# Decoder of two layers with relative-position attention and routed experts

A Trainium2 kernel in Tile, and a series of changes to it. Each change is traced through the code, then its result is given.

The kernel keeps eight batches `x[b]` in SBUF and runs a relative-position attention layer, a feed-forward layer, a second attention, and a router that scatters token rows through DRAM to 32 experts. The first attention walks 256 `steps` of (batch, head group, query block, head pair). In each step `products` and `near_keys` build scores for two heads in two PSUM banks `sc` on TensorE, and `weights` reads them on VectorE and exponentiates on ScalarE. `strips` works `AHEAD` = 5 steps in front: its position strips go through DRAM tiles `shift` and come back skewed as windows in `wins`, finished by GpSimd adds. Dependencies on tiles order the engines, pool slots bound the reuse, and the `tc.manual_schedule()` blocks keep the order of the code, with projections and other work hung on steps by `plan`.

## The inputs

The reference program's inputs, by name, type and shape:

~~~text
L0_attn_hidden_states: float32 [8, 512, 256]
L0_attn_attention_mask: float32 [4, 256]
L0_attn_rel_embeddings: float32 [128, 256]
L0_attn_Wq: float32 [256, 256]
L0_attn_bq: float32 [256]
L0_attn_Wk: float32 [256, 256]
L0_attn_bk: float32 [256]
L0_attn_Wv: float32 [256, 256]
L0_attn_bv: float32 [256]
L0_attn_Wo: float32 [256, 256]
L0_attn_bo: float32 [256]
L0_attn_ln_scale: float32 [256]
L0_attn_ln_bias: float32 [256]
L0_ffn_W1: float32 [1024, 256]
L0_ffn_b1: float32 [1024]
L0_ffn_W2: float32 [256, 1024]
L0_ffn_b2: float32 [256]
L0_ffn_scale: float32 []
L1_attn_Wqkv: float32 [768, 256]
L1_attn_bqkv: float32 [768]
L1_attn_Wproj: float32 [256, 256]
L1_attn_bproj: float32 [256]
L1_ffn_router_weight: float32 [32, 256]
L1_ffn_router_bias: float32 [32]
L1_ffn_gate_w: float32 [32, 128, 256]
L1_ffn_up_w: float32 [32, 128, 256]
L1_ffn_down_w: float32 [32, 256, 128]
L1_ffn_shared_gate_w: float32 [256, 256]
L1_ffn_shared_up_w: float32 [256, 256]
L1_ffn_shared_down_w: float32 [256, 256]
~~~

## The kernel

This version passes the check below. Parts that the changes do not touch are left out, as marked.

~~~python
from collections import deque
from contextlib import ExitStack
from functools import partial
import numpy as np
import concourse.bass as bass
import concourse.tile as tile
from concourse import mybir
from concourse._compat import with_exitstack
from concourse.masks import make_identity
F32 = mybir.dt.float32
I32 = mybir.dt.int32
U32 = mybir.dt.uint32
AF = mybir.ActivationFunctionType
ALU = mybir.AluOpType
AX = mybir.AxisListType
PSUM = bass.MemoryType.PSUM
DRAM = bass.MemoryType.DRAM
P = 128
B, S, H = 8, 512, 256
NT = S // P
NK = H // P
NH, HD = 16, 16
NG = 4
NC = NG // 2
W = 256
WIN = 3 * P
NSHIFT = 4
AHEAD = 5
SCALE = 1.0 / float(np.sqrt(np.float32(48.0)))
FF = 1024
NF = FF // P
NE = 32
TOPK = 4
ROUTE_SCALE = 2.5
LOW = -3.0e38
NTOK = B * S
NB = B * NT
NS = NTOK * TOPK // P + NE
TILES = 8
ROW = 264
def _batch_norm_stats(nc, pool, tiles, eps, mhalf):
    n = len(tiles)
    mv = pool.tile([P, n, 2], F32, tag=f"mv{n}", name="mv")
    for i, t in enumerate(tiles):
        st = pool.tile([P, 6], F32, tag="bnst", name="st", bufs=4)
        nc.vector.bn_stats(st, t)
        nc.vector.bn_aggr(mv[:, i, :], st)
    var = pool.tile([P, n], F32, tag=f"var{n}", name="var")
    nc.vector.tensor_scalar(var, mv[:, :, 1], eps, None, ALU.add)
    rstd = pool.tile([P, n], F32, tag=f"rstd{n}", name="rstd")
    nc.gpsimd.tensor_tensor(rstd, var, mhalf[:, :n], ALU.pow)
    return mv, rstd
def _normalize(nc, out, x, mv, rstd, i):
    nc.vector.tensor_scalar(out, x, mv[:, i, 0:1], rstd[:, i : i + 1], ALU.subtract, ALU.mult)
class _Evacuate:
    def __init__(self, nc, pattern="av"):
        self.nc, self.pattern, self.n = nc, pattern, 0
# ... lines 58 to 64 left out
def _transpose_rows(nc, psum, evac, outT, tiles, ident):
    n = len(tiles)
    for k in range(NK):
        pt = psum.tile([P, S], F32, tag="misc", name="pt")
# ... lines 69 to 71 left out
def _l0_attention(nc, tc, a, x, ident, mhalf, carry, prefetch):
    with ExitStack() as ctx:
        pool = lambda name, bufs, **kw: ctx.enter_context(tc.tile_pool(name=name, bufs=bufs, **kw))
# ... lines 75 to 82 left out
        wqk = carry.tile([P, 2, NK, NH, 32], F32, tag="w1", name="wqk")
        wq, wk = wqk[:, 0], wqk[:, 1]
        wv = wp.tile([P, NK, H], F32, tag="wv", name="wv")
        wo = carry.tile([P, NC, H], F32, tag="wo", name="wo")
        posw = carry.tile([P, 2, NG, W], F32, tag="w2", name="pos")
        posc, posp = posw[:, 0], posw[:, 1]
        bias = wp.tile([P, 4, NG], F32, tag="bias", name="bias")
        xns = [carry.tile([P, NT, H], F32, tag=f"xn{n}", name=f"xn{n}") for n in range(3)]
        xnT = carry.tile([P, NK, S], F32, tag="xnT0", name="xnT")
        def load(b):
            nc.sync.dma_start(x[b], a["x"][b].rearrange("(t p) c -> p t c", p=P))
        def misc(name):
            if now < 0:
                return ps_t.tile([P, S], F32, tag="pst", name=name)
            return ps_m.tile([P, S], F32, tag="misc", name=name)
        def busy(n, w):
            idle = misc("idle")
            for _ in range(n):
                nc.tensor.matmul(idle, w[:, :P], w[:, :S], start=True, stop=True)
        def turn(b, k):
            pt = misc("pt")
            for t in range(NT):
# ... lines 105 to 107 left out
        shift = [dram.tile([4 * P, 2 * W], F32, tag=f"shift{n}", name=f"shift{n}") for n in range(NSHIFT)]
        sm, rows = {}, {}
        vs = [wp.tile([P, NT, 2, NH // 2, 2 * HD], F32, tag=f"v{n}", name=f"v{n}") for n in range(2)]
        winc, cleared = [None] * (2 * NT), list(vs)
        for p in range(2):
            for i, width in ((0, S + 2 * P), (1, S + 3 * P)):
                w = wp.tile([P, 2, width], F32, tag=f"winc{i}{p}", name="winc")
                cleared.append(w)
                winc[2 * i + p], winc[2 * (NT - 1 - i) + p] = w[:, :, :S], w[:, :, width - S :]
        def values(b, t):
            pv = misc("pv")
            for k in range(NK):
                nc.tensor.matmul(
                    pv[:, :H], xnT[:, k, t * P : (t + 1) * P], wv[:, k, :], start=k == 0, stop=k == NK - 1
                )
            by_head = lambda w: w.rearrange("p (h d) -> p h d", d=HD)
            for o in range(2):
                s = slice(o * H // 2, (o + 1) * H // 2)
                nc.vector.tensor_tensor(
                    vs[b % 2][:, t, o, :, HD * o : HD * o + HD], by_head(pv[:, s]), by_head(rows["bv"][:, s]), ALU.add
                )
        def projection(b, g):
            pqs = {}
            def half(w, n, scale, part):
                if part == 0:
                    pq = pqs[n] = misc("pq")
                    for k in range(NK):
                        nc.tensor.matmul(
                            pq,
                            w[:, k, 4 * g : 4 * g + 4, :].rearrange("p h e -> p (h e)"),
                            xnT[:, k, :],
                            start=k == 0,
                            stop=k == NK - 1,
                        )
                    return
                if n == 0:
                    sm[b, g] = [sb.tile([P, S], F32, tag=f"sm{m}", name=f"sm{m}") for m in range(4)]
                for m in (n, n + 1):
                    nc.scalar.activation(sm[b, g][m], pqs[n], AF.Identity, bias=bias[:, m, g : g + 1], scale=scale)
            return [partial(half, wq, 0, -SCALE), partial(half, wk, 2, 1.0)]
        first = projection(0, 0)
        with tc.tile_pool(name="a_pos", bufs=1) as pp:
            b_rows = {n: pp.tile([P, NH, 32], F32, tag=n, name=n) for n in ("bq", "bk")}
            relT = pp.tile([P, NK, P], F32, tag="relT", name="relT")
            oh = pp.tile([P, 2, W], F32, tag="oh", name="oh")
            tail = pp.tile([P, 2], F32, tag="tail", name="tail")
# ... lines 154 to 161 left out
            for name in ("bv", "bo", "ln_scale", "ln_bias"):
                rows[name] = (wp if name == "bv" else carry).tile([P, H], F32, tag=name, name=name)
            nc.sync.dma_start(rows["bv"], a["bv"].partition_broadcast(P))
            aside = wp.tile([P, 2, P], F32, tag="aside", name="aside")
            nc.sync.dma_start(aside[:, 0, :], a["later"])
            nc.sync.dma_start(aside[:, 1, :], a["earlier"])
            zeros = pp.tile([P, 8 * W], F32, tag="zeros", name="zeros")
# ... lines 169 to 176 left out
            def normalized(pool, b):
                stats = []
                def measure(t):
                    stats.append(_batch_norm_stats(nc, pool, [x[b][:, i, :] for i in (t, t + 1)], 1e-5, mhalf))
                def norm(t):
                    for i in range(2):
                        _normalize(nc, xns[b % 3][:, t + i, :], x[b][:, t + i, :], *stats[t // 2], i)
                return [partial(f, t) for f in (measure, norm) for t in (0, 2)]
# ... lines 185 to 194 left out
            pk = pp.tile([P, NH, 32], F32, tag="pk", name="pk")
            ends = []
            def products():
                for (w, name), e0 in (((wq, "bq"), HD), ((wk, "bk"), HD + 2)):
                    for n, f in enumerate(ends):
                        e = e0 + n
                        for part in (w[:, 0], w[:, 1], b_rows[name]):
                            prod = pp.tile([P, NH, HD], F32, tag="prod", name="prod", bufs=4)
                            nc.gpsimd.tensor_tensor(prod, part[:, :, :HD], f, ALU.mult)
                            nc.vector.tensor_reduce(
                                part[:, :, e : e + 1].rearrange("p h e -> p (h e)"), prod, AX.X, ALU.add
                            )
                            yield
            pb = ps_m.tile([P, S], F32, tag="misc", name="pb")
            def bias_columns(n, name, e):
                row = pp.tile([P, NH, 32], F32, tag=f"row{n}", name=f"row{n}")
                nc.scalar.copy(row, b_rows[name])
                nc.gpsimd.memset(row[:, :, e : e + 1], 1.0)
                for g in range(NG):
                    c = NG * n + g
                    nc.tensor.matmul(
                        pb[:, c : c + 1],
                        row[:, 4 * g : 4 * g + 4, :].rearrange("p h e -> p (h e)"),
                        ident[:, 0:1],
                        start=True,
                        stop=True,
                    )
            with tc.manual_schedule():
# ... lines 223 to 227 left out
                for n, c in enumerate((P - 1, 0)):
                    f = pp.tile([P, NH, HD], F32, tag=f"end{n}", name=f"end{n}")
# ... lines 230 to 239 left out
                for g in range(NG):
                    for t, dst in ((0, posc), (1, posp)):
                        pe = ps_a.tile([P, S], F32, tag="psa", name="pe")
# ... lines 243 to 250 left out
                for _ in range(3):
                    next(some)
                turn(0, 0)
                turn(0, 1)
                values(0, 0)
                values(0, 1)
                bias_columns(0, "bq", HD + 2)
                bias_columns(1, "bq", HD + 3)
                for _ in some:
                    pass
                values(0, 2)
                values(0, 3)
                first[0](0)
                bias_columns(2, "bk", HD)
                bias_columns(3, "bk", HD + 1)
                first[1](0)
                flat = bias.rearrange("p n g -> p (n g)")
                nc.vector.tensor_scalar(flat[:, : 2 * NG], pb[:, : 2 * NG], -SCALE, None, ALU.mult)
                nc.vector.tensor_copy(flat[:, 2 * NG :], pb[:, 2 * NG : 4 * NG])
                for w in cleared[3:]:
                    nc.vector.memset(w, 0.0)
        sb = pool("a_sb", 2)
        ctx_ps = ps_c.tile([P, S], F32, tag="ctx", name="ctx_ps")
        def near(i):
            lo, hi = max(0, i - 1), min(NT, i + 2)
            return lo, hi, (lo - i + 1) * P, (hi - i + 1) * P
        steps = [(b, g, i, p) for b in range(B) for g in range(NG) for i in range(NT) for p in range(2)]
        wins, totals = {}, {}
        reads, adds = [], []
        cns = {b: [] for b in range(B)}
        rest = []
        def project(b, g):
            def whole(f):
                f(0)
                f(1)
            return [partial(whole, f) for f in projection(b, g)]
        def heads(p):
            return [slice(32 * r, 32 * r + 32) for r in (2 * p, 2 * p + 1)]
        def strips(u, between=None):
            b, g, i, p = steps[u]
            s = sm[b, g]
            pas = [ps_a.tile([P, S], F32, tag="psa", name="pa") for j in range(2)]
            for t, (src, pos) in enumerate(((s[0], posc), (s[2], posp))):
                for pa, rs in zip(pas, heads(p)):
                    nc.tensor.matmul(
                        pa[:, t * W : (t + 1) * W], src[rs, i * P : (i + 1) * P], pos[rs, g, :], start=True, stop=True
                    )
                if t == 0 and between is not None:
                    between()
            st = sb.tile([P, 4, W], F32, tag="strip", name="strip", bufs=3)
            for j in range(2):
                nc.scalar.copy(st[:, 2 * j : 2 * j + 2, :].rearrange("p t w -> p (t w)"), pas[j])
            own = sb.tile([P, 2, 2, P], F32, tag="own", name="own", bufs=3)
            nc.gpsimd.tensor_tensor(
                own,
                aside.unsqueeze(2).to_broadcast([P, 2, 2, P]),
                st[:, :, W - 1 : W].rearrange("p (j t) o -> p t j o", t=2).to_broadcast([P, 2, 2, P]),
                ALU.mult,
            )
            d = shift[u % NSHIFT]
            nc.sync.dma_start(
                bass.AP(d.tensor, d.offset + P + 1, [[2 * W, P], [2 * W * P, 4], [1, W - 1]]), st[:, :, : W - 1]
            )
            wc = winc[u % (2 * NT)]
            wk_ = sb.tile([P, 2, WIN], F32, tag="winp", name="winp", bufs=8)
            def read():
                lo, hi, c0, c1 = near(i)
                for t, dst in ((1, wk_[:, :, c0:c1]), (0, wc[:, :, lo * P : hi * P])):
                    nc.sync.dma_start(
                        dst,
                        bass.AP(
                            d.tensor,
                            d.offset + t * 2 * W * P + P + c0,
                            [[2 * W - 1, P], [4 * W * P, 2], [1, c1 - c0]],
                        ),
                    )
            def add():
                for t, dst in ((1, wk_[:, :, P : 2 * P]), (0, wc[:, :, i * P : (i + 1) * P])):
                    nc.gpsimd.tensor_tensor(dst, dst, own[:, t], ALU.add)
            reads.append(read)
            adds.append(add)
            if len(reads) > 1:
                reads.pop(0)()
            if len(adds) > 2:
                adds.pop(0)()
            wins[u] = wc, wk_
        def products(n):
            b, g, i, p = steps[n]
            s = sm[b, g]
            scs = [ps_s.tile([P, S], F32, tag="pss", name="sc") for j in range(2)]
            cut = i * P
            def part(side_, c0, c1):
                for sc, rs in zip(scs, heads(p)):
                    nc.tensor.matmul(
                        sc[:, c0:c1], s[side_][rs, cut : cut + P], s[2 + side_][rs, c0:c1], start=c0 == 0, stop=False,
                        skip_group_check=True,
                    )
            parts = [partial(part, side_, c0, c1) for side_, c0, c1 in ((0, 0, cut), (1, cut, S)) if c0 < c1]
            return scs, parts
        def near_keys(n, j, sc):
            i = steps[n][2]
            lo, hi, c0, c1 = near(i)
            for m in range(lo, hi):
                nc.tensor.matmul(
                    sc[:, m * P : (m + 1) * P],
                    wins[n + 2 * (m - i)][1][:, j, (i - m + 1) * P : (i - m + 2) * P],
                    ident,
                    start=False,
                    stop=m == hi - 1,
                    is_transpose=True,
                    skip_group_check=True,
                )
        def weights(n, j, sc):
            b, g, i, p = steps[n]
            e = sb.tile([P, S], F32, tag="e", name="e", bufs=4)
            low = sb.tile([P, 1], F32, tag="low", name="low", bufs=6)
            nc.vector.tensor_tensor_reduce(e, sc, wins[n][0][:, j, :], 1.0, -LOW, ALU.add, ALU.min, low)
            r = 2 * p + j
            r = 2 * r + g % 2
            nc.scalar.activation(e, e, AF.Exp, bias=low, scale=-1.0, accum_out=totals[b, g // 2][:, i, r : r + 1])
            return e
        def turned(es):
            banks = [ps_t.tile([P, S], F32, tag="pst", name="et_ps") for _ in range(2)]
            for j, e in enumerate(es):
                for m in range(NT):
                    for f, bank in enumerate(banks):
                        rs, c = slice(64 * f, 64 * f + 64), (j * NT + m) * 64
                        nc.tensor.transpose(bank[:, c : c + 64], e[rs, m * P : (m + 1) * P], ident[rs, rs])
            et = sb.tile([P, 2, 2, NT, 64], F32, tag="et", name="et", bufs=4)
            for f, bank in enumerate(banks):
                nc.vector.tensor_copy(et[:, f].rearrange("p j m q -> p (j m q)"), bank)
            return [et[:, :, j] for j in range(2)]
        def weigh(n, ets, part):
# ... lines 384 to 397 left out
            c = carry.tile([P, S], F32, tag="cn", name="cn", bufs=2)
            nc.scalar.copy(c, ctx_ps)
            rec = sb.tile([P, NT, 8], F32, tag="rec", name="rec")
            nc.vector.reciprocal(rec, totals.pop((b, g // 2)))
            wide = sb.tile([P, NT, P], F32, tag="wide", name="wide", bufs=1)
# ... lines 403 to 406 left out
        def divide(b, c, wide):
            spread = ps_m.tile([P, S], F32, tag="misc", name="spread")
# ... lines 409 to 412 left out
        def finish(b):
            xn = xns[b % 3]
            stats = []
            def out(t, bank, pool):
                po = bank("po")
                for g in range(NC):
                    nc.tensor.matmul(
                        po[:, :H], cns[b][g][:, t * P : (t + 1) * P], wo[:, g, :], start=g == 0, stop=g == NC - 1
                    )
                nc.vector.tensor_tensor(xn[:, t, :], xn[:, t, :], po[:, :H], ALU.add)
                nc.gpsimd.tensor_tensor(xn[:, t, :], xn[:, t, :], rows["bo"], ALU.add)
            def measure(t, bank, pool):
                stats.append(_batch_norm_stats(nc, pool, [xn[:, i, :] for i in (t, t + 1)], 1e-7, mhalf))
            def norm(first, bank, pool):
                for t in (first, first + 1):
                    _normalize(nc, xn[:, t, :], xn[:, t, :], *stats[first // 2], t - first)
                    nc.gpsimd.tensor_tensor(xn[:, t, :], xn[:, t, :], rows["ln_scale"], ALU.mult)
                    nc.gpsimd.tensor_tensor(xn[:, t, :], xn[:, t, :], rows["ln_bias"], ALU.add)
                    nc.gpsimd.tensor_tensor(x[b][:, t, :], x[b][:, t, :], xn[:, t, :], ALU.add)
            return [*[partial(out, t) for t in range(NT)], *[partial(f, t) for f in (measure, norm) for t in (0, 2)]]
        plan, quotients = {}, {b: deque() for b in range(B)}
        def slot(steps, fs):
            for n, f in zip(steps, fs):
                plan.setdefault(n, []).append(f)
        for b in range(B):
            n = 8 * NG * b
            for g in range(1, NG):
                slot((n + 8 * g - 8, n + 8 * g - 7), project(b, g))
            slot((n + 21, n + 35), [lambda b=b: quotients[b].popleft()()] * 2)
            done = finish(b)
            if b + 1 == B:
                rest.extend(done)
                continue
            slot((n + 36, n + 37, n + 38, n + 39, n + 40, n + 41, n + 48, n + 49), [partial(f, misc, sb) for f in done])
            slot((n + 24, n + 25), project(b + 1, 0))
            slot(range(n + 26, n + 30), [partial(values, b + 1, t) for t in range(NT)])
            slot((n + 20, n + 22), [partial(turn, b + 1, k) for k in range(NK)])
            slot((n - 8, n - 7, n, n + 1) if b else (0, 1, 8, 9), normalized(sb, b + 1))
        with tc.manual_schedule():
            for f in first:
                f(1)
            for u in range(AHEAD):
# ... lines 455 to 457 left out
                if u < AHEAD - 1:
                    busy(1, posc[:, 0:2].rearrange("p g w -> p (g w)"))
            es, ets = None, deque()
            for now in range(len(steps) + 3):
                n = now
                if n < len(steps):
                    b, g, i, p = steps[n]
                    if (i, p) == (0, 0):
                        if g % 2 == 0:
                            totals[b, g // 2] = sb.tile([P, NT, 8], F32, tag="totals", name="totals", bufs=2)
                    scs, parts = products(n)
                    parts.pop(0)()
                    more = parts.pop() if parts else None
                    if n + AHEAD < len(steps):
                        strips(n + AHEAD, more)
                    else:
                        if more is not None:
                            more()
                        for todo in (reads, adds):
                            if todo:
                                todo.pop(0)()
                    new = []
                    for j in range(2):
                        near_keys(n, j, scs[j])
                        new.append(weights(n, j, scs[j]))
                if n <= len(steps):
                    if es:
                        ets.extend(turned(es))
                    es = new
                if n % 2 and len(ets) >= 4:
                    four = [ets.popleft() for _ in range(4)]
                    weigh(n - 3, four, 0)
                elif n % 2 == 0 and n >= 4:
                    weigh(n - 4, four, 1)
                for f in plan.pop(n, ()):
# ... lines 493 to 499 left out
class _FFN:
    def __init__(self, nc, tc, a, x, ident, mhalf, carry, dram, rows):
# ... lines 502 to 504 left out
        self.b1 = carry.tile([P, NF], F32, tag="b1", name="b1")
        self.b2 = carry.tile([P, H], F32, tag="b2", name="b2")
        self.scale = carry.tile([P, 1], F32, tag="scale", name="scale")
        self.token_rows = [dram.tile([16, H], F32, tag=f"token_rows{n}", name=f"token_rows{n}") for n in range(2)]
        self.xn, self.xnT, self.stats, self.w = {}, {}, {}, {}
    def constants(self, *_):
        nc, a = self.nc, self.a
        nc.sync.dma_start(self.b1, a["b1_col"])
        nc.sync.dma_start(self.b2, a["b2"].partition_broadcast(P))
        nc.sync.dma_start(self.scale, a["lora_scale"].partition_broadcast(P))
    def load(self, *_):
        nc, a = self.nc, self.a
        self.w1 = self.carry.tile([P, NK, FF], F32, tag="w1", name="w1")
        nc.sync.dma_start(self.w1, a["w1T"].rearrange("(k p) m -> p k m", p=P))
    def load2(self, *_):
        nc, a = self.nc, self.a
        self.w2 = self.carry.tile([P, NF, H], F32, tag="w2", name="w2")
        nc.sync.dma_start(self.w2, a["w2T"].rearrange("(k p) m -> p k m", p=P))
    def prefetch(self):
# ... lines 524 to 532 left out
        }
    def measure(self, b, bank, pool):
        self.stats[b] = _batch_norm_stats(
            self.nc, pool, [self.x[b][:, t, :] for t in range(NT)], 1e-5, self.mhalf
        )
    def norm(self, b, bank, pool):
        nc = self.nc
        xn = self.xn[b] = (pool if b else self.carry).tile([P, NT, H], F32, tag="xn" if b else "xn0", name="xn")
# ... lines 541 to 544 left out
    def even_rows(self, b, half, pool, tag):
        even = pool.tile([P, 4, H], F32, tag=tag, name="even")
        rows = self.token_rows[b % 2].rearrange("(i two) c -> two i c", two=2)[0]
        self.nc.sync.dma_start(even, rows[4 * half : 4 * half + 4].partition_broadcast(P))
        return even
    def spread_first(self, *_):
        self.first = self.even_rows(0, 0, self.carry, "xn2")
    def spread(self, b, pool):
        even = [self.even_rows(b, 0, pool, "even0") if b else self.first, self.even_rows(b, 1, pool, "even1")]
        w1 = pool.tile([P, NK, FF], F32, tag="w1b", name="w1b")
        w2 = pool.tile([P, NF, H], F32, tag="w2b", name="w2b")
        self.w[b] = even, w1, w2
    def turn(self, b, k, bank, pool):
        nc = self.nc
        if k == 0:
            self.xnT[b] = (pool if b else self.carry).tile([P, NK, S], F32, tag="xnT" if b else "xnT0", name="xnT")
# ... lines 561 to 565 left out
        if k == NK - 1:
            self.odd = self.carry.tile([P, NK, 8], F32, tag="odd", name="odd", bufs=2)
# ... lines 568 to 587 left out
    def run(self, rest, after):
        nc, tc, x, rows = self.nc, self.tc, self.x, self.rows
        with ExitStack() as ctx:
            pool = lambda name, bufs, **kw: ctx.enter_context(tc.tile_pool(name=name, bufs=bufs, **kw))
# ... lines 592 to 597 left out
            def bank(name):
                return ps_m.tile([P, S], F32, tag="misc", name=name)
            empty = wp.tile([P, ROW], F32, tag="empty", name="empty")
            spare = wp.tile([P, NS], I32, tag="spare", name="spare")
            def hidden(b, f):
                ph = ps_h.tile([P, S], F32, tag="psh", name="ph")
# ... lines 604 to 608 left out
            def output(b, t):
                po = ps_o.tile([P, S], F32, tag="pso", name="po")
# ... lines 611 to 615 left out
            def fill(n):
                part = slice(n * NS // B, (n + 1) * NS // B)
                to = rows.rearrange("(s p) c -> p s c", p=P)[:, part]
                filled.append(nc.sync.dma_start(to, empty.unsqueeze(1).to_broadcast([P, NS // B, ROW])))
# ... lines 620 to 626 left out
            with tc.manual_schedule():
# ... lines 628 to 632 left out
                for b in range(B):
                    hT = sb.tile([P, NF, S], F32, tag="hT", name="hT")
# ... lines 635 to 668 left out
def _halves(x, u):
    h, p = divmod(u, B // 2)
    return [x[2 * p + r][:, 2 * h + t, :] for r in range(2) for t in range(2)]
class _L1Inputs:
    def __init__(self, nc, tc, a, x, mhalf, wp):
        self.nc, self.tc, self.a, self.x, self.mhalf, self.wp = nc, tc, a, x, mhalf, wp
        self.stats, self.xl = {}, {}
    def load(self):
        nc, a, wp = self.nc, self.a, self.wp
        self.wqkv = wp.tile([P, NK, 3 * H], F32, tag="wqkv", name="wqkv")
        self.wproj = wp.tile([P, NK, H], F32, tag="wproj", name="wproj")
        self.bcol = wp.tile([P, 6], F32, tag="bcol", name="bcol")
        self.bproj = wp.tile([P, H], F32, tag="bproj", name="bproj")
        self.heads = wp.tile([P, NK, 32], F32, tag="heads", name="heads")
# ... lines 683 to 687 left out
    def measure(self, u):
        self.stats[u] = _batch_norm_stats(self.nc, self.wp, _halves(self.x, u), 1e-5, self.mhalf)
    def shift(self, u):
        mv, rstd = self.stats[u]
        shift = self.wp.tile([P, NT], F32, tag="shift", name="shift", bufs=2)
        self.nc.vector.scalar_tensor_tensor(shift, mv[:, :, 0], -1.0, rstd, ALU.mult, ALU.mult)
        self.stats[u] = rstd, shift
    def norm(self, u):
        rstd, shift = self.stats.pop(u)
        xl = self.xl[u] = self.wp.tile([P, NT, H], F32, tag="xl", name="xl")
# ... lines 698 to 702 left out
    def __init__(self, engine):
        self.engine, self.last = engine, None
    def __getattr__(self, name):
        def call(*args, **kw):
            self.last = getattr(self.engine, name)(*args, **kw)
            return self.last
        return call
def _l1(nc, tc, a, x, out, ident, mhalf, rows, results, filled, inputs, early):
    U = B
    seen = lambda u: 4 if u % 4 < 2 else 8
    with ExitStack() as ctx:
        pool = lambda name, bufs, **kw: ctx.enter_context(tc.tile_pool(name=name, bufs=bufs, **kw))
        routing, attention = ExitStack(), ExitStack()
        wp = routing.enter_context(tc.tile_pool(name="m_w", bufs=1, side="right"))
        sb = routing.enter_context(tc.tile_pool(name="m_sb", bufs=2, side="right"))
        ap = attention.enter_context(tc.tile_pool(name="b_sb", bufs=1))
        ps_a = routing.enter_context(tc.tile_pool(name="m_psa", bufs=2, space=PSUM))
        ps_d = routing.enter_context(tc.tile_pool(name="m_psd", bufs=3, space=PSUM))
        ps_u = routing.enter_context(tc.tile_pool(name="m_psu", bufs=1, space=PSUM))
        ps_o = routing.enter_context(tc.tile_pool(name="m_pso", bufs=1, space=PSUM))
        vec = _Recorded(nc.vector)
        rw = wp.tile([P, NK, NE], F32, tag="rw", name="rw")
        nc.sync.dma_start(rw, a["routerT"].rearrange("(k p) m -> p k m", p=P))
        shared = []
        for half in range(2):
            s = slice(half * P, (half + 1) * P)
            gate = wp.tile([P, NK, P], F32, tag=f"gate{half}", name="gate")
            up = wp.tile([P, NK, P], F32, tag=f"up{half}", name="up")
            down = wp.tile([P, H], F32, tag=f"down{half}", name="down")
# ... lines 732 to 738 left out
        ):
            consts[name] = wp.tile([P, *shape], F32, tag=name, name=name)
            nc.sync.dma_start(consts[name], a[name].partition_broadcast(P))
        for name, width in (("earlier", P), ("pages", 2)):
            consts[name] = wp.tile([P, width], F32, tag=name, name=name)
            nc.sync.dma_start(consts[name], a[name])
        rb, before, earlier, pages = (consts[n] for n in ("router_bias", "before", "earlier", "pages"))
        dest = wp.tile([P, NB, TOPK], I32, tag="dest", name="dest")
        nc.sync.dma_start(dest, a["dest"])
        ones = wp.tile([P, P], F32, tag="ones", name="ones")
        nc.gpsimd.memset(ones, 1.0)
        pay = wp.tile([P, NT, TOPK, ROW], F32, tag="pay", name="pay")
        nc.gpsimd.memset(pay[:, :, :, H:], 0.0)
        past = wp.tile([P, NB + 1, NE], F32, tag="past", name="past")
        nc.gpsimd.memset(past[:, 0, :], 0.0)
        room = wp.tile([NE, U + 1], F32, tag="room", name="room")
        nc.gpsimd.memset(room, 0.0)
        lead = wp.tile([NE, U + 1], F32, tag="lead", name="lead")
        nc.gpsimd.memset(lead, 0.0)
        bounds = wp.tile([P, U, NE], F32, tag="bounds", name="bounds")
        scattered = {"rows": [], "results": []}
        def after(ins, others):
            info = mybir.DependencyInfo(mybir.DependencyClass.Sync, mybir.DependencyReason.DATA)
            for o in others:
                tc.add_manual_dep(ins.ins, o.ins.name, info, reason="rows of DRAM")
        def scatter(group, to, index, source, last):
            ins = nc.gpsimd.indirect_dma_start(
                to, bass.IndirectOffsetOnAxis(ap=index, axis=0), source, None, bounds_check=last
            )
            tc.declare_no_dep(ins.ins, group=group, reason="rows are distinct")
            tc.add_to_no_dep_group(group, ins.ins)
            if group == "results":
                tc.declare_no_dep(ins.ins, group="gathers", reason="rows gathered are finished")
            if group == "rows":
                after(ins, filled)
            scattered[group].append(ins)
            return ins
        waiting = deque()
        def pace(free=False):
            for _ in range(min(2, len(waiting))):
                ins = waiting.popleft()()
                if not free:
                    after(ins, [vec.last])
# ... lines 782 to 788 left out
        def quick(name):
            return ps_a.tile([P, S], F32, tag="psa", name=name)
        def slow(name):
            return ps_d.tile([P, S], F32, tag="psd", name=name)
# ... lines 793 to 802 left out
        def turn1(u, c):
            if c == 0:
                xlT[u] = ap.tile([P, NK, S], F32, tag="xlT", name="xlT")
# ... lines 806 to 809 left out
        def project(u, c):
            to, tag, bufs = ((q, "q", 3), (k, "k", 6))[c // NK]
            if c % NK == 0:
                to[u] = ap.tile([P, NK, S], F32, tag=tag, name=tag, bufs=bufs)
            pq = quick("pq")
            for i in range(NK):
                nc.tensor.matmul(
                    pq, inputs.wqkv[:, i, c * P : (c + 1) * P], xlT[u][:, i, :], start=i == 0, stop=i == NK - 1
                )
            nc.scalar.activation(to[u][:, c % NK, :], pq, AF.Identity, bias=inputs.bcol[:, c : c + 1])
        def tokens(u, half):
            if half == 0:
                v[u] = ap.tile([P, NT, H], F32, tag="v", name="v", bufs=6)
# ... lines 823 to 834 left out
        def of_row(u, m):
            return u // 4 * 4 + m // 2, m % 2
        def multiplied(u, m):
            n, r = of_row(u, m)
            p = prods[u, m] = ap.tile([P, NK, 2, S // 2], F32, tag="prod", name="prod", bufs=5)
# ... lines 840 to 843 left out
        def summed(u, g):
# ... lines 845 to 855 left out
            sums[u, g] = ap.tile([P, S], F32, tag="sum", name="sum")
            nc.scalar.copy(sums[u, g], ps)
        def scored(u, g):
            if g == 0:
                sc[u] = ap.tile([P, 8, NT * NH], F32, tag="sc", name="sc")
# ... lines 861 to 867 left out
        def softmax1(u):
            s = sc[u][:, : seen(u), :]
            top = ap.tile([P, NT * NH], F32, tag="top", name="top")
# ... lines 871 to 873 left out
        def softmax2(u):
            s = sc[u][:, : seen(u), :]
            total = ap.tile([P, NT * NH], F32, tag="total", name="total")
# ... lines 877 to 879 left out
        def weighted(u, m):
            n, r = of_row(u, m)
            values[u, m] = w = ap.tile([P, NT, H], F32, tag="value", name="value", bufs=3)
# ... lines 883 to 889 left out
        def gathered(u, m):
            if m == 0:
                turned[u] = [ps_o.tile([P, S], F32, tag=f"pso{c}", name=f"ao{c}") for c in range(NK)]
# ... lines 893 to 904 left out
            if last:
                aoT = ap.tile([P, NK, S], F32, tag="aoT", name="aoT")
# ... lines 907 to 909 left out
        def two_tiles(u, r):
            h, p = divmod(u, 4)
            return x[2 * p + r][:, 2 * h : 2 * h + 2, :]
        def biased(u):
            for r in range(2):
                two = two_tiles(u, r)
                vec.tensor_tensor(two, two, inputs.bproj.unsqueeze(1).to_broadcast([P, 2, H]), ALU.add)
# ... lines 917 to 931 left out
        def measure2(u):
            stats[u] = _batch_norm_stats(nc, sb, _halves(x, u), 1e-5, mhalf)
        def norm2(u):
            mv, rstd = stats.pop(u)
            shift = sb.tile([P, NT], F32, tag="shift", name="shift")
            vec.scalar_tensor_tensor(shift, mv[:, :, 0], -1.0, rstd, ALU.mult, ALU.mult)
            xn[u] = sb.tile([P, NT, H], F32, tag="xn", name="xn", bufs=1)
# ... lines 939 to 942 left out
        def copied(u, i):
            nc.scalar.copy(pay[:, :, i, :H], xn[u])
        def turn2(u):
            xT[u] = (sb if u + 1 < U else keep).tile([P, NK, S], F32, tag="xT", name="xT", bufs=1)
# ... lines 947 to 951 left out
        def logits(u):
# ... lines 953 to 959 left out
            scores = sb.tile([P, NT, NE], F32, tag="scores", name="scores")
            nc.scalar.activation(scores, pl, AF.Sigmoid)
            scores_of[u] = scores
        def route(u):
            scores = scores_of.pop(u)
            sfc = sb.tile([P, NT, NE], F32, tag="sfc", name="sfc", bufs=1)
            vec.tensor_tensor(sfc, scores, rb.unsqueeze(1).to_broadcast([P, NT, NE]), ALU.add)
            best = sb.tile([P, NT * 4, 8], F32, tag="best", name="best", bufs=1)
# ... lines 968 to 970 left out
            grp = sb.tile([P, NT, 4], F32, tag="grp", name="grp", bufs=1)
# ... lines 972 to 974 left out
            over = sb.tile([P, NT, 4, 4], F32, tag="over", name="over", bufs=1)
            same = sb.tile([P, NT, 4, 4], F32, tag="same", name="same", bufs=1)
# ... lines 977 to 985 left out
            rank = sb.tile([P, NT, 4], F32, tag="rank", name="rank", bufs=1)
# ... lines 987 to 989 left out
            tmp = sb.tile([P, NT, NE + 4], F32, tag="tmp", name="tmp", bufs=1)
# ... lines 991 to 997 left out
            top = sb.tile([P, NT, 8], F32, tag="top", name="top", bufs=1)
            left = sb.tile([P, NT, NE + 4], F32, tag="left", name="left", bufs=1)
# ... lines 1000 to 1004 left out
            sel = sb.tile([P, NT, NE], F32, tag="sel", name="sel", bufs=1)
# ... lines 1006 to 1009 left out
            w = sb.tile([P, NT, NE], F32, tag="wt", name="wt", bufs=1)
            vec.tensor_tensor(w, sel, scores, ALU.mult)
            total = sb.tile([P, NT], F32, tag="total", name="total")
# ... lines 1013 to 1016 left out
        def count(u):
# ... lines 1018 to 1020 left out
            whole = sb.tile([NE, 1], I32, tag="whole", name="whole")
# ... lines 1022 to 1024 left out
            more = sb.tile([NE, 1], F32, tag="more", name="more")
            vec.tensor_tensor(more, room[:, u + 1 : u + 2], room[:, u : u + 1], ALU.subtract)
            mores[u] = more
        def take(u):
# ... lines 1029 to 1033 left out
            tab = sb.tile([NE, 4], F32, tag="tab", name="tab")
# ... lines 1035 to 1038 left out
            back = sb.tile([NE, 1], F32, tag="back", name="back")
# ... lines 1040 to 1042 left out
        def send(u):
# ... lines 1044 to 1053 left out
            rule = sb.tile([P, 4, NE], F32, tag="rule", name="rule", bufs=1)
            vec.tensor_copy(rule, by)
            vec.tensor_copy(bounds[:, u, :], rule[:, 3, :])
            key = sb.tile([P, NT, NE], F32, tag="key", name="key", bufs=1)
# ... lines 1058 to 1062 left out
            top = sb.tile([P, NT, 8], F32, tag="tops", name="tops")
            for t in range(NT):
                vec.max(top[:, t, :], key[:, t, :])
            slot = sb.tile([P, NT, TOPK], I32, tag="slot", name="slot")
            vec.tensor_scalar(slot, top[:, :, :TOPK], 1.0, None, ALU.subtract)
            eq = sb.tile([P, NT, TOPK, NE], F32, tag="eq", name="eq", bufs=1)
# ... lines 1069 to 1075 left out
            weight = sb.tile([P, NT, TOPK], F32, tag="weight", name="weight", bufs=1)
# ... lines 1077 to 1081 left out
            for t in range(NT):
                for i in range(TOPK):
                    waiting.append(
                        partial(scatter, "rows", rows, slot[:, t, i : i + 1].bitcast(U32), pay[:, t, i, :], NS * P - 1)
                    )
        def hidden(u, half):
            gate, up, _ = shared[half]
            pg = quick("pg")
            pu = ps_u.tile([P, S], F32, tag="psu", name="pu")
# ... lines 1091 to 1093 left out
            act = sb.tile([P, S], F32, tag="act", name="act")
            nc.scalar.activation(act, pg, AF.Silu)
            hids[u, half] = act, pu
        def gated(u, half):
            act, pu = hids[u, half]
            hid = sb.tile([P, S], F32, tag=f"hid{half}", name="hid", bufs=1)
            vec.tensor_tensor(hid, act, pu, ALU.mult)
            hids[u, half] = hid
# ... lines 1102 to 1116 left out
        def experts():
            far = sb.tile([P, 2, B * NE], F32, tag="eq", name="far", bufs=1)
# ... lines 1119 to 1124 left out
            index = wp.tile([P, 2], F32, tag="index", name="index")
# ... lines 1126 to 1138 left out
        def at(time, f, *args):
            events.append((time, len(events), partial(f, *args)))
        def hop(f, *args, first, then):
            made = []
            def begin():
                made.append(f(*args))
                next(made[0])
# ... lines 1146 to 1154 left out
        def normalized(u, t, rest=3.2):
            at(t, inputs.measure, u)
            at(t + rest, inputs.shift, u)
            at(t + rest + 0.1, inputs.norm, u)
# ... lines 1159 to 1215 left out
        WAITS = {0: 5, 1: 2, 4: 5, 5: 1, 6: 3, 7: 3}
        late_shared = []
        T = [40.0 if seen(u) == 4 else 48.0 for u in range(U)]
# ... lines 1219 to 1236 left out
        store = keep.tile([P, NE, 3 * H], F32, tag="store", name="store")
        for e in range(0, NE, 4):
            nc.sync.dma_start(store[:, e : e + 4, :], a["experts"][e : e + 4].rearrange("e p c -> p e c"))
        number = keep.tile([P, NS], I32, tag="number", name="number")
# ... lines 1241 to 1261 left out
        def fetch(s):
            r = tp.tile([P, ROW], F32, tag="r", name="r", bufs=TILES + 3)
# ... lines 1264 to 1275 left out
        def spread(r):
            pt = ps_r.tile([P, S], F32, tag="psr", name="ptr")
            for k in range(NK):
                nc.tensor.transpose(pt[:, k * P : (k + 1) * P], r[:, k * P : (k + 1) * P], ident)
            rT = tp.tile([P, H], F32, tag="rT", name="rT", bufs=3)
            nc.vector.tensor_copy(rT, pt[:, :H])
            return rT
        def expert_hidden(w, rT):
            pg = ps_e.tile([P, S], F32, tag="pse", name="pge")
# ... lines 1285 to 1288 left out
            act = tp.tile([P, P], F32, tag="acte", name="acte", bufs=3)
            nc.scalar.activation(act, pg[:, :P], AF.Silu)
            hid = tp.tile([P, P], F32, tag="hide", name="hide", bufs=3)
            nc.vector.tensor_tensor(hid, act, pg[:, P : 2 * P], ALU.mult)
            return hid
        def turned_hidden(hid):
            pt = ps_t.tile([P, S], F32, tag="pst", name="pth")
            nc.tensor.transpose(pt[:, :P], hid, ident)
            hidT = tp.tile([P, P], F32, tag="hidT", name="hidT", bufs=3)
            nc.vector.tensor_copy(hidT, pt[:, :P])
            return hidT
        def result(w, r, hid):
            po = ps_y.tile([P, S], F32, tag="psy", name="poe")
            nc.tensor.matmul(po[:, :H], hid, w[:, 2 * H :], start=True, stop=True)
            y = tp.tile([P, H], F32, tag="y", name="y", bufs=4)
            nc.scalar.activation(y, po[:, :H], AF.Copy, scale=r[:, H + 1 : H + 2])
            scatter("results", results, r[:, H : H + 1].bitcast(U32), y, NTOK * TOPK + NS * P - 1)
        z = {}
        def gather(u, t, sent):
            h, p = divmod(u, 4)
            i = NT * (2 * p + t // 2) + 2 * h + t % 2
            z[u, t] = tp.tile([P, TOPK, H], F32, tag="z", name="z", bufs=5)
            ins = nc.sync.dma_start(
                z[u, t].rearrange("p k c -> p (k c)"),
                results[i * P * TOPK : (i + 1) * P * TOPK, :].rearrange("(p k) c -> p (k c)", k=TOPK),
            )
            tc.declare_no_dep(ins.ins, group="results", reason="its results are those sent")
            tc.add_to_no_dep_group("gathers", ins.ins)
            after(ins, sent)
        def add(b, t, part):
            w = z[b, t]
            if part == 0:
# ... lines 1321 to 1332 left out
        def finish(b, s):
            sent = scattered["results"][-16:]
            for t in range(NT):
                beside.setdefault(s + 3 + 3 * t, []).append(partial(gather, b, t, sent))
                for part in range(3):
                    beside.setdefault(s + 8 + 3 * t + part, []).append(partial(add, b, t, part))
            for r in range(2):
                beside.setdefault(s + 22 + r, []).append(partial(put, b, (r,)))
# ... lines 1341 to 1374 left out
def decoder_kernel(ctx: ExitStack, tc: tile.TileContext, a: dict, out: bass.AP):
    nc = tc.nc
    keep = ctx.enter_context(tc.tile_pool(name="keep", bufs=1))
    x = []
    for b in range(B):
        x.append(keep.tile([P, NT, H], F32, tag=f"x{b}", name=f"x{b}"))
    nc.scalar.dma_start(x[0], a["x"][0].rearrange("(t p) c -> p t c", p=P))
    ident = keep.tile([P, P], F32, tag="ident", name="ident")
    make_identity(nc, ident)
    mhalf = keep.tile([P, 8], F32, tag="mhalf", name="mhalf")
    nc.gpsimd.memset(mhalf, -0.5)
    dram = ctx.enter_context(tc.tile_pool(name="sorted", bufs=1, space=DRAM))
    rows = dram.tile([NS * P, ROW], F32, tag="rows", name="rows")
    results = dram.tile([(NTOK * TOPK + NS * P), H], F32, tag="results", name="results")
    with ExitStack() as carried:
        carry = carried.enter_context(tc.tile_pool(name="carry", bufs=1))
        ffn = _FFN(nc, tc, a, x, ident, mhalf, carry, dram, rows)
        rest = _l0_attention(nc, tc, a, x, ident, mhalf, carry, ffn.prefetch())
        with tc.tile_pool(name="early", bufs=1, side="right") as early:
# ... lines 1394 to 1397 left out
def _buckets(r):
    d = np.abs(r)
    d = np.where(d < 32, 31, d)
    far = np.ceil(np.log(d / 32) / np.log(127 / 32) * 31 - 1e-6) + 32
    return np.where(d <= 32, d, far * np.sign(r)).astype(np.int64)
# ... lines 1403 to 1432 left out
def _spread(w):
    out = np.zeros((*w.shape[:-1], NH, 32), w.dtype)
    out[..., :HD] = w.reshape(*w.shape[:-1], NH, HD)
    return out.reshape(*w.shape[:-1], NH * 32)
def _odd_last(w):
    return w.reshape(-1, NC, 2, H // NG).transpose(0, 2, 1, 3).reshape(w.shape)
def _experts(gate, up, down):
    first = np.concatenate([gate, up], axis=1).transpose(0, 2, 1).reshape(NE, NK, P, H).transpose(0, 2, 1, 3)
    return np.concatenate([first.reshape(NE, P, NK * H), down.transpose(0, 2, 1)], axis=2)
# ... lines 1442 to 1472 left out
def kernel(**inputs):
# ... lines 1474 to 1477 left out
    for name, v in _layout({k: np.asarray(v) for k, v in inputs.items()}).items():
        v = np.ascontiguousarray(v)
        arrays[f"in_{name}"] = v
        args[name] = nc.dram_tensor(f"in_{name}", v.shape, mybir.dt.from_np(v.dtype), kind="ExternalInput").ap()
    out = nc.dram_tensor("out", (B, S, H), F32, kind="ExternalOutput").ap()
# ... lines 1483 to 1487 left out
~~~

## The check

Each version is built for the chip and then run in the instruction-level simulator with its race detector on. The run must end, and the outputs must be finite and agree with the reference within bounds. A version can fail by a data race (a PSUM bank conflict among them), a semaphore race, a deadlock, NaN or inf, wrong values, a read of memory that it has not written, or a refusal by the build. The simulator fills memory that was never written with NaN and refuses most reads of bytes that still belong to an earlier tile. Tile gives a tile its slot at its first write; tiles of one tag take their slots in the order in which the code first writes them, while other ready work may be reordered; a deadlock over slots is found when the kernel is built.

## Change 1, to the kernel above

~~~diff
--- before.py
+++ after.py
@@ -347,19 +347,23 @@
                     )
             parts = [partial(part, side_, c0, c1) for side_, c0, c1 in ((0, 0, cut), (1, cut, S)) if c0 < c1]
             return scs, parts
-        def near_keys(n, j, sc):
+        def near_keys(n, scs):
             i = steps[n][2]
             lo, hi, c0, c1 = near(i)
-            for m in range(lo, hi):
-                nc.tensor.matmul(
-                    sc[:, m * P : (m + 1) * P],
-                    wins[n + 2 * (m - i)][1][:, j, (i - m + 1) * P : (i - m + 2) * P],
-                    ident,
-                    start=False,
-                    stop=m == hi - 1,
-                    is_transpose=True,
-                    skip_group_check=True,
-                )
+            for turn_ in range(2):
+                for m in range(lo, hi):
+                    for j, sc in enumerate(scs):
+                        f = (j + turn_) % 2
+                        rs = slice(64 * f, 64 * f + 64)
+                        nc.tensor.matmul(
+                            sc[:, m * P + 64 * f : m * P + 64 * f + 64],
+                            wins[n + 2 * (m - i)][1][rs, j, (i - m + 1) * P : (i - m + 2) * P],
+                            ident[rs, rs],
+                            start=False,
+                            stop=turn_ == 1 and m == hi - 1,
+                            is_transpose=True,
+                            skip_group_check=True,
+                        )
         def weights(n, j, sc):
             b, g, i, p = steps[n]
             e = sb.tile([P, S], F32, tag="e", name="e", bufs=4)
@@ -477,8 +481,8 @@
                             if todo:
                                 todo.pop(0)()
                     new = []
+                    near_keys(n, scs)
                     for j in range(2):
-                        near_keys(n, j, scs[j])
                         new.append(weights(n, j, scs[j]))
                 if n <= len(steps):
                     if es:
~~~

The change cuts each transposing matmul of `near_keys` into two 64-row pieces, alternates them between the two `sc` banks in two turns, and issues both banks' pieces before either call of `weights`. Two things are to be checked: whether pieces from different row halves never write one `sc` bank at the same time, and whether the 64-column pieces together add every near column to the products exactly once.

Step 0 has `i` = 0, so `near` gives `lo` = 0 and `hi` = 2, and `near_keys(n, scs)` issues eight pieces. With `f = (j + turn_) % 2`, turn 0 sends rows 0–63 to `scs[0]`: `m` = 0 into columns 0–63, then `m` = 1 into columns 128–191. One piece into `scs[1]` follows. Turn 1 opens with `j` = 0 and `f` = 1: rows 64–127 into columns 64–127 of `scs[0]`.

Both writes span 128 partitions of one bank, and their stationary operands start at partitions 0 and 64, two row tiles of one 64-row tiling mode. The loop holds only `nc.tensor.matmul` calls, with no drain and no other engine between. The Trainium skill, "PSUM — Partial Sum Buffer", states that software must order such writes, because row tiles of one mode collide in a bank and quadrant. Disjoint columns do not help, and starting in order still lets the two overlap.

The columns themselves are complete: for each `m` a bank receives `f` = 0 and `f` = 1 once, 128 columns. The race on `scs[0]` remains.

Verdict: it fails with a data race.

Result: the version failed with a data race.

~~~text
PsumBankConflict: PSUM bank conflict (core 0): PE WRITE(sc_455) and the earlier PE WRITE(sc_455) both use PSUM bank 2, partitions 0-31, and nothing orders them: the earlier instruction is PE instruction #86 and engine PE is only synchronized with PE instructions through #77. PSUM collision: two Tensor Engine matmuls from different row tiles (stationary operands at SBUF partitions 0 and 64, tiling mode 64x128) write the same PSUM bank quadrant (partitions 0-127 and 0-127) without ordering. The PE array runs different row tiles of one tiling mode concurrently; on trn2 this is NRT error 1004 (PSUM_COLLISION) at 4 or more fp32 columns per matmul and silently wrong sums at 1-2 columns. Order the two with a semaphore wait, or put them on different banks. (neuron-cc's scheduler fences such pairs, in a pass concourse does not run; Tile serializes the accesses to each PSUM bank.)
[cut]
~~~

## Change 2, to the kernel above

~~~diff
--- before.py
+++ after.py
@@ -1,6 +1,7 @@
 from collections import deque
 from contextlib import ExitStack
 from functools import partial
+from itertools import zip_longest
 import numpy as np
 import concourse.bass as bass
 import concourse.tile as tile
@@ -129,16 +130,16 @@
         def projection(b, g):
             pqs = {}
             def half(w, n, scale, part):
-                if part == 0:
-                    pq = pqs[n] = misc("pq")
-                    for k in range(NK):
-                        nc.tensor.matmul(
-                            pq,
-                            w[:, k, 4 * g : 4 * g + 4, :].rearrange("p h e -> p (h e)"),
-                            xnT[:, k, :],
-                            start=k == 0,
-                            stop=k == NK - 1,
-                        )
+                if part < NK:
+                    if part == 0:
+                        pqs[n] = misc("pq")
+                    nc.tensor.matmul(
+                        pqs[n],
+                        w[:, part, 4 * g : 4 * g + 4, :].rearrange("p h e -> p (h e)"),
+                        xnT[:, part, :],
+                        start=part == 0,
+                        stop=part == NK - 1,
+                    )
                     return
                 if n == 0:
                     sm[b, g] = [sb.tile([P, S], F32, tag=f"sm{m}", name=f"sm{m}") for m in range(4)]
@@ -260,10 +261,12 @@
                     pass
                 values(0, 2)
                 values(0, 3)
-                first[0](0)
+                for k in range(NK):
+                    first[0](k)
                 bias_columns(2, "bk", HD)
                 bias_columns(3, "bk", HD + 1)
-                first[1](0)
+                for k in range(NK):
+                    first[1](k)
                 flat = bias.rearrange("p n g -> p (n g)")
                 nc.vector.tensor_scalar(flat[:, : 2 * NG], pb[:, : 2 * NG], -SCALE, None, ALU.mult)
                 nc.vector.tensor_copy(flat[:, 2 * NG :], pb[:, 2 * NG : 4 * NG])
@@ -280,10 +283,10 @@
         cns = {b: [] for b in range(B)}
         rest = []
         def project(b, g):
-            def whole(f):
-                f(0)
-                f(1)
-            return [partial(whole, f) for f in projection(b, g)]
+            def last(f):
+                f(NK - 1)
+                f(NK)
+            return [part for f in projection(b, g) for part in (partial(f, 0), partial(last, f))]
         def heads(p):
             return [slice(32 * r, 32 * r + 32) for r in (2 * p, 2 * p + 1)]
         def strips(u, between=None):
@@ -338,28 +341,32 @@
             b, g, i, p = steps[n]
             s = sm[b, g]
             scs = [ps_s.tile([P, S], F32, tag="pss", name="sc") for j in range(2)]
+            near_keys(n, scs, 0)
             cut = i * P
             def part(side_, c0, c1):
                 for sc, rs in zip(scs, heads(p)):
                     nc.tensor.matmul(
-                        sc[:, c0:c1], s[side_][rs, cut : cut + P], s[2 + side_][rs, c0:c1], start=c0 == 0, stop=False,
+                        sc[:, c0:c1], s[side_][rs, cut : cut + P], s[2 + side_][rs, c0:c1], start=False, stop=False,
                         skip_group_check=True,
                     )
             parts = [partial(part, side_, c0, c1) for side_, c0, c1 in ((0, 0, cut), (1, cut, S)) if c0 < c1]
             return scs, parts
-        def near_keys(n, j, sc):
+        def near_keys(n, scs, turn_):
             i = steps[n][2]
             lo, hi, c0, c1 = near(i)
             for m in range(lo, hi):
-                nc.tensor.matmul(
-                    sc[:, m * P : (m + 1) * P],
-                    wins[n + 2 * (m - i)][1][:, j, (i - m + 1) * P : (i - m + 2) * P],
-                    ident,
-                    start=False,
-                    stop=m == hi - 1,
-                    is_transpose=True,
-                    skip_group_check=True,
-                )
+                for j, sc in enumerate(scs):
+                    f = (j + turn_) % 2
+                    rs = slice(64 * f, 64 * f + 64)
+                    nc.tensor.matmul(
+                        sc[:, m * P + 64 * f : m * P + 64 * f + 64],
+                        wins[n + 2 * (m - i)][1][rs, j, (i - m + 1) * P : (i - m + 2) * P],
+                        ident[rs, rs],
+                        start=turn_ == 0 and m == lo,
+                        stop=turn_ == 1 and m == hi - 1,
+                        is_transpose=True,
+                        skip_group_check=True,
+                    )
         def weights(n, j, sc):
             b, g, i, p = steps[n]
             e = sb.tile([P, S], F32, tag="e", name="e", bufs=4)
@@ -437,20 +444,20 @@
         for b in range(B):
             n = 8 * NG * b
             for g in range(1, NG):
-                slot((n + 8 * g - 8, n + 8 * g - 7), project(b, g))
+                slot([max(n + 8 * g - 9 + m, 0) for m in range(4)], project(b, g))
             slot((n + 21, n + 35), [lambda b=b: quotients[b].popleft()()] * 2)
             done = finish(b)
             if b + 1 == B:
                 rest.extend(done)
                 continue
-            slot((n + 36, n + 37, n + 38, n + 39, n + 40, n + 41, n + 48, n + 49), [partial(f, misc, sb) for f in done])
-            slot((n + 24, n + 25), project(b + 1, 0))
-            slot(range(n + 26, n + 30), [partial(values, b + 1, t) for t in range(NT)])
-            slot((n + 20, n + 22), [partial(turn, b + 1, k) for k in range(NK)])
+            slot((n + 36, n + 37, n + 38, n + 43, n + 40, n + 47, n + 48, n + 49), [partial(f, misc, sb) for f in done])
+            slot(range(n + 23, n + 27), project(b + 1, 0))
+            slot(range(n + 27, n + 31), [partial(values, b + 1, t) for t in range(NT)])
+            slot((n + 19, n + 20), [partial(turn, b + 1, k) for k in range(NK)])
             slot((n - 8, n - 7, n, n + 1) if b else (0, 1, 8, 9), normalized(sb, b + 1))
         with tc.manual_schedule():
             for f in first:
-                f(1)
+                f(NK)
             for u in range(AHEAD):
                 strips(u)
                 if u >= 2:
@@ -476,10 +483,9 @@
                         for todo in (reads, adds):
                             if todo:
                                 todo.pop(0)()
-                    new = []
-                    for j in range(2):
-                        near_keys(n, j, scs[j])
-                        new.append(weights(n, j, scs[j]))
+                    nc.tensor.drain()
+                    near_keys(n, scs, 1)
+                    new = [weights(n, j, sc) for j, sc in enumerate(scs)]
                 if n <= len(steps):
                     if es:
                         ets.extend(turned(es))
~~~

The change splits `near_keys` into half-array turns before and after the products, moves `start=True` to the first turn, adds `nc.tensor.drain()`, and spreads projections over more slots of `plan`. Two things are to be checked: whether each `sc` column is overwritten by its first matmul and accumulated by the rest, and whether each window in `wins` has its `read` and `add` issued before the earlier turn.

`near_keys(n, scs, 0)` is called right after `scs` is allocated. Its `m == lo` piece has `start=True` once per bank and spans 128 partitions, so it clears the written-bits of the whole bank; later turn 0 pieces find clear bits and overwrite. Each `part` has `start=False`, and the ranges 0–`cut` and `cut`–512 cover every column once: they add where turn 0 wrote and overwrite elsewhere. The Trainium skill, "PSUM — Partial Sum Buffer", states this rule. Turn 1 finds every bit set and adds. `nc.tensor.drain()` idles TensorE first, so the swapped row halves never meet in a bank.

`strips(u)` issues `read` u−1 (`len(reads) > 1`) and `add` u−2 (`len(adds) > 2`). Before step n's turn 0, strips through n+4 are issued, hence reads through n+3 and adds through n+2. The farthest window, `m` = `i`+1, is n+2. At the tail, step 251 pops `read` 255, which step 253 needs, and steps 251 and 252 pop adds 254 and 255, which steps 254 and 255 need.

The spread projection of group g ends at step n+8g−6, with n here its batch's first step; `strips` first uses it at n+8g−5. No `turn`, `values`, `out` or quotient is planned on the steps where a half is open, so none asks for a `misc` tile while its bank is held.

Verdict: it passes the check.

Result: the version passed the check.

## Change 3, on top of change 2

~~~diff
--- before.py
+++ after.py
@@ -1,7 +1,6 @@
 from collections import deque
 from contextlib import ExitStack
 from functools import partial
-from itertools import zip_longest
 import numpy as np
 import concourse.bass as bass
 import concourse.tile as tile
@@ -25,6 +24,7 @@
 NC = NG // 2
 W = 256
 WIN = 3 * P
+SYNC = mybir.DependencyInfo(mybir.DependencyClass.Sync, mybir.DependencyReason.DATA)
 NSHIFT = 4
 AHEAD = 5
 SCALE = 1.0 / float(np.sqrt(np.float32(48.0)))
@@ -341,7 +341,7 @@
             b, g, i, p = steps[n]
             s = sm[b, g]
             scs = [ps_s.tile([P, S], F32, tag="pss", name="sc") for j in range(2)]
-            near_keys(n, scs, 0)
+            fence = near_keys(n, scs, 0)
             cut = i * P
             def part(side_, c0, c1):
                 for sc, rs in zip(scs, heads(p)):
@@ -350,15 +350,15 @@
                         skip_group_check=True,
                     )
             parts = [partial(part, side_, c0, c1) for side_, c0, c1 in ((0, 0, cut), (1, cut, S)) if c0 < c1]
-            return scs, parts
-        def near_keys(n, scs, turn_):
+            return scs, parts, fence
+        def near_keys(n, scs, turn_, fence=None):
             i = steps[n][2]
             lo, hi, c0, c1 = near(i)
             for m in range(lo, hi):
                 for j, sc in enumerate(scs):
                     f = (j + turn_) % 2
                     rs = slice(64 * f, 64 * f + 64)
-                    nc.tensor.matmul(
+                    piece = nc.tensor.matmul(
                         sc[:, m * P + 64 * f : m * P + 64 * f + 64],
                         wins[n + 2 * (m - i)][1][rs, j, (i - m + 1) * P : (i - m + 2) * P],
                         ident[rs, rs],
@@ -367,6 +367,13 @@
                         is_transpose=True,
                         skip_group_check=True,
                     )
+                    if turn_ and m == lo and j == 0:
+                        tc.add_manual_dep(piece.ins, fence.ins.name, SYNC, reason="halves of the array share a bank")
+            if turn_:
+                return None
+            fence = nc.scalar.nop()
+            tc.add_manual_dep(fence.ins, piece.ins.name, SYNC, reason="halves of the array share a bank")
+            return fence
         def weights(n, j, sc):
             b, g, i, p = steps[n]
             e = sb.tile([P, S], F32, tag="e", name="e", bufs=4)
@@ -472,7 +479,7 @@
                     if (i, p) == (0, 0):
                         if g % 2 == 0:
                             totals[b, g // 2] = sb.tile([P, NT, 8], F32, tag="totals", name="totals", bufs=2)
-                    scs, parts = products(n)
+                    scs, parts, fence = products(n)
                     parts.pop(0)()
                     more = parts.pop() if parts else None
                     if n + AHEAD < len(steps):
@@ -483,8 +490,7 @@
                         for todo in (reads, adds):
                             if todo:
                                 todo.pop(0)()
-                    nc.tensor.drain()
-                    near_keys(n, scs, 1)
+                    near_keys(n, scs, 1, fence)
                     new = [weights(n, j, sc) for j, sc in enumerate(scs)]
                 if n <= len(steps):
                     if es:
~~~

The change replaces `nc.tensor.drain()` with a ScalarE `nop`, `fence`, which depends on the first turn's last piece and on which the second turn's first piece depends, and drops an unused import. Two things are to be checked: whether that chain keeps matmuls from different row tiles from writing one `sc` bank together, and whether `fence` in ScalarE's queue closes no cycle of waits with TensorE.

Turn 0's last `piece` has `m` = `hi - 1` and `j` = 1. `fence = nc.scalar.nop()` has a `SYNC` dependence on it, and turn 1's piece at `m == lo and j == 0` has one on `fence`. The Trainium skill, "TensorE: Matmul & The Clock Gate", states that matmuls complete in program order, so that piece's completion covers every turn 0 write to both banks. Turn 1's other pieces start behind its first. The `part` matmuls between use 32-row slices from `heads(p)`, one per bank; that is another tiling mode, and the collision concerns row tiles of one mode.

`fence` joins ScalarE's queue in `products(n)`, behind the copies of `strips(n + 4)` and ahead of those of `strips(n + 5)` and the `AF.Exp` of `weights(n)`. The piece it awaits needs reads and adds issued before step n and `sc` slots read by earlier `weights`. The `pas` matmuls between the turns need `psa` slots that copies ahead of `fence` release. Turn 1 follows `fence` in the code. Every wait points backward in the order that `tc.manual_schedule()` keeps, so no circle closes.

Verdict: it passes the check.

Result: the version passed the check.

## Change 4, on top of change 2

~~~diff
--- before.py
+++ after.py
@@ -1,7 +1,6 @@
 from collections import deque
 from contextlib import ExitStack
 from functools import partial
-from itertools import zip_longest
 import numpy as np
 import concourse.bass as bass
 import concourse.tile as tile
@@ -483,7 +482,6 @@
                         for todo in (reads, adds):
                             if todo:
                                 todo.pop(0)()
-                    nc.tensor.drain()
                     near_keys(n, scs, 1)
                     new = [weights(n, j, sc) for j, sc in enumerate(scs)]
                 if n <= len(steps):
~~~

The change removes `nc.tensor.drain()` from before the second turn of `near_keys`, along with the import of `zip_longest`. Two things are to be checked: whether second-turn pieces never write an `sc` bank while matmuls from another row tile are still writing it, and whether `weights` still reads each `sc` only after all its matmuls have landed.

Step 0 has `i` = 0, so `m` is 0 and 1. `near_keys(n, scs, 0)` writes rows 0–63 into columns 0–63 and 128–191 of `scs[0]`. Behind that second write TensorE receives one piece into `scs[1]`, two `part` matmuls (`cut` = 0 leaves only the range 0–512) and four matmuls of `strips(5)`. Then `near_keys(n, scs, 1)` opens with rows 64–127 into columns 64–127 of `scs[0]`.

Those seven matmuls wait for windows, for `sm` and for `psa` slots, all settled by instructions issued before turn 0. None carries a semaphore wait for a turn 0 piece to end; the deleted line held TensorE until those pieces had ended. Row tiles at partitions 0 and 64 of the 64-row mode can run concurrently, both writes cover all four quadrants of one bank, and PSUM does not arbitrate. Position on the queue orders their starts without keeping them apart, so turn 1's first piece races on `scs[0]`.

The read in `weights` keeps its order: `tensor_tensor_reduce` is on VectorE, and its dependence on the matmuls into `sc` crosses engines, so it has its own wait. The collision comes before it.

Verdict: it fails with a data race.

Result: the version failed with a data race.

~~~text
PsumBankConflict: PSUM bank conflict (core 0): PE WRITE(sc_455) and the earlier PE WRITE(sc_455) both use PSUM bank 2, partitions 0-31, and nothing orders them: the earlier instruction is PE instruction #80 and engine PE is only synchronized with PE instructions through #77. PSUM collision: two Tensor Engine matmuls from different row tiles (stationary operands at SBUF partitions 0 and 64, tiling mode 64x128) write the same PSUM bank quadrant (partitions 0-127 and 0-127) without ordering. The PE array runs different row tiles of one tiling mode concurrently; on trn2 this is NRT error 1004 (PSUM_COLLISION) at 4 or more fp32 columns per matmul and silently wrong sums at 1-2 columns. Order the two with a semaphore wait, or put them on different banks. (neuron-cc's scheduler fences such pairs, in a pass concourse does not run; Tile serializes the accesses to each PSUM bank.)
[cut]
~~~
